# A change to a kernel

A Trainium2 kernel in raw Bass. Each change is traced through the code before it is run; then its result is given, and at the end why.

## The inputs

From the reference program:

~~~python
kernel_name = 'mk_adj_resnorm_d2_adj_r2_a4bab5'
_drawn_inputs = setup_inputs
def setup_inputs(seed: int=0):
    np.random.seed(seed)
    _w = jnp.asarray
    def _rec_inputs():
        import jax
        import jax.numpy as jnp
        _gk = jax.random.key(seed)
        x = -0.001003 + 1 * jax.random.normal(jax.random.fold_in(_gk, 1), (6144, 128), jnp.float32)
        _w = (1.0 + jnp.arange(6144, dtype=jnp.float32)) ** (-0.5)
        _w = _w / _w.mean()
        _pij = jnp.clip(0.000651042 * _w[:, None] * _w[None, :], 0.0, 1.0)
        _a = jax.random.uniform(jax.random.fold_in(_gk, 2), (6144, 6144)) < _pij
        adj = _a.astype(jnp.int32)
        return (x, adj)
    x, adj = _rec_inputs()
    def _L0_gnn_setup():
        import jax, jax.numpy as jnp
        import numpy as np
        M = 6144
        N = 6144
        D = 128
        TEMPERATURE = 0.07
        NEG_PAD = jnp.float32(-2 ** 32 + 1)
        key = jax.random.key(seed)
        k1, k2, k3, k4 = jax.random.split(key, 4)
        xx_anchor = jax.random.normal(k1, (M, D), dtype=jnp.float32)
        inp = jax.random.normal(k2, (N, D), dtype=jnp.float32)
        adj = (jax.random.uniform(k3, (M, N)) < 0.002).astype(jnp.int32)
        limit = jnp.sqrt(6.0 / (D + D)).astype(jnp.float32)
        weight = jax.random.uniform(k4, (D, D), minval=-limit, maxval=limit, dtype=jnp.float32)
        return {'xx_anchor': xx_anchor, 'input': inp, 'adj': adj, 'weight': weight}
    _L0_gnn_all = _L0_gnn_setup()
    _L0_gnn_in = {k: v for k, v in _L0_gnn_all.items() if k in ('input', 'weight')}
    del _L0_gnn_all
    def _L1_gnn_setup():
        import jax, jax.numpy as jnp
        import numpy as np
        N = 4096
        IN_F = 128
        OUT_F = 128
        ALPHA = 0.2
        NEG_INF = -9000000000000000.0
        key = jax.random.key(seed)
        k1, k2, k3, k4, k5 = jax.random.split(key, 5)
        mole_out = jax.random.normal(k1, (N, IN_F), dtype=jnp.float32)
        adj = jax.random.randint(k2, (N, N), 0, 2, dtype=jnp.int32)
        W = jax.random.normal(k3, (IN_F, OUT_F), dtype=jnp.float32) / np.sqrt(IN_F)
        a1 = jax.random.normal(k4, (OUT_F,), dtype=jnp.float32) / np.sqrt(2 * OUT_F)
        a2 = jax.random.normal(k5, (OUT_F,), dtype=jnp.float32) / np.sqrt(2 * OUT_F)
        return {'mole_out': mole_out, 'adj': adj, 'W': W, 'a1': a1, 'a2': a2}
    _L1_gnn_all = _L1_gnn_setup()
    _L1_gnn_in = {k: v for k, v in _L1_gnn_all.items() if k in ('W', 'a1', 'a2')}
    del _L1_gnn_all
    return {'x': x, 'adj': adj, 'L0_gnn_input': _L0_gnn_in['input'], 'L0_gnn_weight': _L0_gnn_in['weight'], 'L1_gnn_W': _L1_gnn_in['W'], 'L1_gnn_a1': _L1_gnn_in['a1'], 'L1_gnn_a2': _L1_gnn_in['a2']}
def setup_inputs(seed=0):
    import zlib
    import numpy as np
    out = dict(_drawn_inputs(seed))
    spreads = {}
    factors = {}
    for name, (base, spread) in spreads.items():
        noise = np.random.default_rng([zlib.crc32(name.encode()), seed]).standard_normal(out[name].shape)
        drawn = base * np.exp(spread * noise) if base else spread * noise
        out[name] = jnp.asarray(drawn.astype(out[name].dtype))
    for name, factor in factors.items():
        out[name] = (out[name] * factor).astype(out[name].dtype)
    return out
~~~

## The kernel

This version passes the check below. Parts that the changes do not touch are left out, as marked.

~~~python
import math
from contextlib import ExitStack
import concourse.bass as bass
from concourse import mybir
P = 128
CHUNK = 512
QUARTERS = 4
LAG = 3
PT_SLOTS = 4
PV_LAG = 2
PARTS = 8
PART_SLOTS = 4
TEMPERATURE = 0.07
SLOPE = 0.2
EPS = 1e-5
SPLIT_SCALE = 64.0
MASK_BIG = 2.0 ** 60
PROB_SHIFT = 14 * math.log(2.0)
ALU = mybir.AluOpType
ACT = mybir.ActivationFunctionType
AX_X = mybir.AxisListType.X
F32, F16, BF16 = mybir.dt.float32, mybir.dt.float16, mybir.dt.bfloat16
I32 = mybir.dt.int32
RMAX = bass.bass_isa.ReduceOp.max
def build(nc, x, adj, inp, w0, w1, a1, a2, edge_rows, out):
    N, D = x.shape
    NB = N // P
    C = N // CHUNK
    QW = N // QUARTERS
    QC = C // QUARTERS
    PB = NB // PARTS
    BPC = CHUNK // P
    NSB = 4
    P1_SLOTS = min(8, N // CHUNK)
    NG = N // CHUNK
    NPT = 2
    assert D == P and N % (QUARTERS * CHUNK) == 0
    EXP_SCALE = 1.0 / (TEMPERATURE * SPLIT_SCALE * SPLIT_SCALE)
    with ExitStack() as ctx:
        def sb(name, shape, dt):
            return ctx.enter_context(nc.sbuf_tensor(name, shape, dt))
        def sem(name):
            return ctx.enter_context(nc.semaphore(name))
        ident = sb("ident", [P, P], F32)
        late = sb("late", [P, 1024], F32)
        zT = sb("zT", [P, 2, N], F16)
        vals = sb("vals", [P, NB, 2 * P], F16)
        adj_sb = sb("adj_sb", [P, QUARTERS, QW], I32)
# ... lines 49 to 55 left out
        w0_sb, w0T, w1T = (x1T[:, i * P:(i + 1) * P] for i in range(3))
# ... lines 57 to 59 left out
        xq = sb("xq", [P, P], F32)
# ... lines 61 to 74 left out
        ps = ctx.enter_context(nc.psum_tensor("ps", [P, 8, CHUNK], F32))
        SCORE0, PT0, PV, MISC = 0, NSB, NSB + NPT, NSB + NPT + 1
        def scores_bank(c):
            return ps[:, SCORE0 + c % NSB, :]
        def row_chunk(par, c, w=CHUNK):
            return rows[:, par * N + c * w:par * N + (c + 1) * w]
        col_of = late[:, 0:5 * NB].rearrange("p (s b) -> p s b", s=5)
        E_OF, D_OF, R_OF = 1, 2, 4
# ... lines 83 to 97 left out
        def p1_slot(n):
            s = n % P1_SLOTS
            return p1[:, s * CHUNK:(s + 1) * CHUNK]
        def work_buf(i):
            return work[:, i * CHUNK:(i + 1) * CHUNK].rearrange("p (k d) -> p k d", d=P)
# ... lines 103 to 108 left out
        adj_in = [sem(f"adj_in{q}") for q in range(QUARTERS)]
        xq_in = sem("xq_in")
# ... lines 111 to 118 left out
        inpT_copied = sem("inpT_copied")
        z_made = sem("z_made")
        z_hi = sem("z_hi")
        z_lo = sem("z_lo")
        vals_hi = sem("vals_hi")
        vals_lo = sem("vals_lo")
        x_turned, xT_hi_set, xT_lo_set = sem("x_turned"), sem("xT_hi_set"), sem("xT_lo_set")
# ... lines 126 to 130 left out
        x1_turned, x1T_set = sem("x1_turned"), sem("x1T_set")
        mask_set = sem("mask_set")
        exp_set = sem("exp_set")
        scored, masked = sem("scored"), sem("masked")
        turned, pT_hi_set, pT_lo_set, pv_done = sem("turned"), sem("pT_hi_set"), sem("pT_lo_set"), sem("pv_done")
        edges_set, edges_out = sem("edges_set"), [sem(f"edges_out{q}") for q in range(QUARTERS)]
        edgesT_in = [sem(f"edgesT_in{i}") for i in range(PART_SLOTS)]
        s_part, s_all = sem("s_part"), sem("s_all")
# ... lines 139 to 151 left out
        ve4_set, rstd4_set, y_set, y_out = sem("ve4_set"), sem("rstd4_set"), sem("y_set"), [sem(f"y_out{i}") for i in range(2)]
        def after(eng, s, count):
            if not isinstance(count, int) or count > 0:
                eng.wait_ge(s, count)
        def alone(eng, s, count):
            if not isinstance(count, int):
                eng.to_reg(count)
            eng.wait_ge(ident_set, 1)
            eng.wait_ge(s, count)
        def at(k):
            return min(k, C - 1)
        def turn_of(t, c):
            return (1, c - LAG) if c >= LAG else (2, C - LAG + c)
        def tiles(eng, body):
            for t in range(4):
                body(t, t % 2, t)
            with eng.Fori(0, (NB - 6) // 2) as pair:
                for par in range(2):
                    body(2 * pair + 4 + par, par, None)
            for t in (NB - 2, NB - 1, NB, NB + 1):
                body(t, t % 2, t)
        def scores_of(known):
            return known is None or known < NB
        def turn_at(known, c):
            if known is None:
                return True
            off, _ = turn_of(known, c)
            return 0 <= known - off < NB
        def ends_tile(known):
            return known is None or known >= 2
        def groups(eng, body):
            for g in range(4):
                body(g, g % 2, g)
            with eng.Fori(0, (NG - 6) // 2) as pair:
                for par in range(2):
                    body(2 * pair + 4 + par, par, None)
            for g in (NG - 2, NG - 1, NG):
                body(g, g % 2, g)
        block = ctx.enter_context(nc.Block())
        @block.sync
        def _(sp):
            inp_rows = inp.rearrange("(b p) d -> p b d", p=P)
            sp.dma_start(w0_sb, w0).then_inc(weights_in, 16)
            sp.dma_start(w1_sb, w1).then_inc(weights_in, 16)
            sp.dma_start(a21[:, 1:2], a1.rearrange("(d a) -> d a", a=1)).then_inc(weights_in, 16)
            sp.dma_start(a21[:, 0:1], a2.rearrange("(d a) -> d a", a=1)).then_inc(weights_in, 16)
            for q in range(QUARTERS):
                b = NB // QUARTERS
                dst = rows[:, q * b * P:(q + 1) * b * P].rearrange("p (b d) -> p b d", d=P)
                sp.dma_start(dst, inp_rows[:, q * b:(q + 1) * b, :]).then_inc(inp_in[q], 16)
            def store_edges(t, q):
                alone(sp, edges_set, QUARTERS * t + q + 1)
                sp.dma_start(edge_rows[bass.ds(t * P, P), q * QW:(q + 1) * QW], edges[:, q, :]).then_inc(edges_out[q], 16)
            def load_tile(t, par, known):
                if scores_of(known):
                    after(sp, x_turned, t)
                    sp.dma_start(xq[:], x[bass.ds(t * P, P), :]).then_inc(xq_in, 16)
                    for q in range(QUARTERS):
                        after(sp, mask_set, QUARTERS * (t - 1) + q + 1 if known != 0 else 0)
                        sp.dma_start(adj_sb[:, q, :], adj[bass.ds(t * P, P), q * QW:(q + 1) * QW]).then_inc(adj_in[q], 16)
                        if known != 0:
                            store_edges(t - 1, q)
                if known == NB:
                    for q in range(QUARTERS):
                        store_edges(t - 1, q)
                if known is None or 1 <= known <= NB:
                    after(sp, x1_turned, t - 2)
                    sp.dma_start(xr[:, 1 - par, :], x[bass.ds((t - 1) * P, P), :]).then_inc(xr_in[1 - par], 16)
            tiles(sp, load_tile)
            for q in range(QUARTERS):
                sp.wait_ge(edges_out[q], 16 * NB)
            sp.wait_ge(masked, C * NB)
            def move_group(g, par, known):
                if known is None or known < NG:
                    for i in range(PARTS):
                        done = NB * g + (i - PART_SLOTS + 1) * PB
                        after(sp, p1_set, done)
                        sp.dma_start_transpose(edgesT[:, i % PART_SLOTS],
                                               edge_rows[bass.ds(g * CHUNK, CHUNK), i * PB * P:(i + 1) * PB * P]
                                               ).then_inc(edgesT_in[i % PART_SLOTS], 16)
                if known != 0:
                    after(sp, y_set, g)
                    sp.dma_start(out[bass.ds((g - 1) * CHUNK, CHUNK), :].rearrange("(k p) d -> p k d", p=P),
                                 y_w[:, 1 - par]).then_inc(y_out[1 - par], 16)
            groups(sp, move_group)
            for i in range(2):
                sp.wait_ge(y_out[i], 16 * NG // 2)
        @block.gpsimd
        def _(pool):
            nc.gpsimd.memset(ident[:], 0.0).then_inc(const_set, 1)
            nc.gpsimd.memset(consts[:], -0.5).then_inc(const_set, 1)
            pool.wait_ge(const_set, 2)
# ... lines 244 to 246 left out
            for q in range(QUARTERS):
                pool.wait_ge(inp_in[q], 16)
                nc.gpsimd.tensor_scalar(vals[:, q * b:(q + 1) * b, 0:P],
                                        rows[:, q * b * P:(q + 1) * b * P].rearrange("p (b d) -> p b d", d=P),
                                        SPLIT_SCALE, None, ALU.mult).then_inc(vals_hi, 1)
            def make_edges(t, q):
                after(pool, edges_out[q], 16 * t)
                alone(pool, mask_set, QUARTERS * t + q + 1)
                nc.gpsimd.tensor_scalar(edges[:, q, :], neg_mask[:, q, :], 1.0 / MASK_BIG, 1.0, ALU.mult,
                                        ALU.add).then_inc(edges_set, 1)
            for q in range(QUARTERS // 2):
                make_edges(0, q)
            def tile_rstd(t, par, known):
                ahead = known is None or known < NB - 1
                if scores_of(known):
                    for q in range(QUARTERS // 2, QUARTERS):
                        make_edges(t, q)
                if ahead:
                    make_edges(t + 1, 0)
                if ends_tile(known):
                    pool.wait_ge(ve_set, t - 1)
                    nc.gpsimd.tensor_tensor(small[:, 4:5], small[:, 3:4], consts[:, 0:1], ALU.pow).then_inc(rstd_set, 1)
                if ahead:
                    make_edges(t + 1, 1)
# ... lines 271 to 273 left out
            def group_side(g, par, known):
                if known is None or known < NG:
                    if known is None or known > 0:
                        pool.wait_ge(acc_done, g)
                    if known is None or known < NG - 2:
                        pool.wait_ge(r_set, 1)
                        nc.gpsimd.tensor_copy(r_stage[:], col_of[:, R_OF, bass.ds((g + 2) * BPC, BPC)])
                    pool.wait_ge(x1T_set, NB)
                    nc.gpsimd.tensor_copy(x1_stage, x1T[:, bass.ds(g * CHUNK, CHUNK)]).then_inc(x1_staged, 1)
                if known == NG:
                    pool.wait_ge(ve4_set, g)
                    nc.gpsimd.tensor_tensor(rstd4, ve4, consts[:], ALU.pow).then_inc(rstd4_set, 1)
                elif known != 0:
                    if known is None or known >= 2:
                        alone(pool, ex_set, g - 1)
                    alone(pool, h_set, g)
# ... lines 290 to 294 left out
                    pool.wait_ge(elu_set, g)
                    if known is None or known >= 2:
                        pool.wait_ge(y_set, g - 1)
                    nc.gpsimd.tensor_tensor(v_w, ex_w, x1r_w, ALU.add).then_inc(v_set, 1)
                    pool.wait_ge(ve4_set, g)
                    nc.gpsimd.tensor_tensor(rstd4, ve4, consts[:], ALU.pow).then_inc(rstd4_set, 1)
            groups(pool, group_side)
        @block.tensor
        def _(pe):
            pe.wait_ge(ident_set, 1)
            pe.wait_ge(weights_in, 64)
            nc.tensor.transpose(ps[:, MISC, 0:P], w0_sb, ident[:])
            nc.tensor.transpose(ps[:, MISC, P:2 * P], w1_sb, ident[:]).then_inc(wT_turned, 1)
            pe.wait_ge(wT_copied, 1)
            nc.tensor.matmul(ps[:, PV, 0:2], w1T, a21[:], start=True, stop=True).then_inc(wa_made, 1)
            def turn_inp(c):
                pe.wait_ge(inp_in[c // QC], 16)
                after(pe, inpT_copied, c - 1)
                for b in range(BPC):
                    mm = nc.tensor.transpose(ps[:, c % 2, b * P:(b + 1) * P],
                                             rows[:, (c * BPC + b) * P:(c * BPC + b + 1) * P], ident[:])
                mm.then_inc(inp_turned, 1)
            turn_inp(0)
            for c in range(C):
                if c + 1 < C:
                    turn_inp(c + 1)
                pe.wait_ge(inpT_copied, c + 1)
                after(pe, z_lo, c - 1)
                nc.tensor.matmul(ps[:, 2 + c % 2, :], w0T, row_chunk(1, c), start=True, stop=True).then_inc(z_made, 1)
            def turn_x(t, par):
                pe.wait_ge(xq_in, 16 * (t + 1))
                after(pe, x1T_set, t - 3)
                nc.tensor.transpose(ps[:, MISC, 0:P], xq[:], ident[:]).then_inc(x_turned, 1)
            turn_x(0, 0)
            pe.wait_ge(z_lo, C)
            pe.wait_ge(vals_lo, QUARTERS)
            pe.wait_ge(wa_copied, 1)
            def attend(t_of, bc):
                n = C * t_of + bc
                pe.wait_ge(pT_lo_set, n + 1)
                if bc == 0:
                    after(pe, att_out, t_of)
                acc = ps[:, PV, 0:2 * P]
                s = bc % PT_SLOTS
                for b in range(BPC):
                    jb = bc * BPC + b
                    cols = slice(b * P, (b + 1) * P)
                    nc.tensor.matmul(acc, pT_hi[:, s, cols], vals[:, jb, :], start=(jb == 0), stop=False,
                                     skip_group_check=True)
                    mm = nc.tensor.matmul(acc[:, P:2 * P], pT_lo[:, s, cols], vals[:, jb, 0:P], start=False,
                                          stop=(jb == NB - 1), skip_group_check=True)
                mm.then_inc(pv_done, 1)
            def tile_steps(t, par, known):
                for c in range(C):
                    if turn_at(known, c):
                        off, bc = turn_of(t, c)
                        pb = par if off == 2 else 1 - par
                        n = C * (t - off) + bc
                        pe.wait_ge(exp_set, C * (t - off) + bc + 1)
                        after(pe, pT_lo_set, n + 1 - NPT)
                        for b in range(BPC):
                            mm = nc.tensor.transpose(ps[:, PT0 + bc % NPT, b * P:(b + 1) * P],
                                                     rows[:, pb * N + bc * CHUNK + b * P:pb * N + bc * CHUNK + (b + 1) * P],
                                                     ident[:])
                        mm.then_inc(turned, 1)
                    if scores_of(known):
                        if c == 0:
                            pe.wait_ge(xT_lo_set, t + 1)
                        after(pe, masked, C * t + c + 1 - NSB)
                        cols = slice(c * CHUNK, (c + 1) * CHUNK)
                        nc.tensor.matmul(scores_bank(c), xT_hi[:, par, :], zT[:, 0, cols], start=True, stop=False)
                        nc.tensor.matmul(scores_bank(c), xT_hi[:, par, :], zT[:, 1, cols], start=False, stop=False)
                        nc.tensor.matmul(scores_bank(c), xT_lo[:, par, :], zT[:, 0, cols], start=False,
                                         stop=True).then_inc(scored, 1)
                    if c < PV_LAG:
                        if known is None or known >= 1 and turn_at(known - 1, C + c - PV_LAG):
                            off, bc = turn_of(t, C + c - PV_LAG)
                            attend(t - off - 1, bc)
                    elif turn_at(known, c - PV_LAG):
                        off, bc = turn_of(t, c - PV_LAG)
                        attend(t - off, bc)
                    if c == at(5) and (known is None or known < NB - 1):
                        turn_x(t + 1, 1 - par)
                    if c == at(11) and ends_tile(known):
                        pe.wait_ge(x1_set, t - 1)
                        pe.wait_ge(xT_lo_set, t + 2 if known is None else min(known + 2, NB))
                        nc.tensor.transpose(ps[:, MISC, P:2 * P], xr[:, par, :], ident[:]).then_inc(x1_turned, 1)
            tiles(pe, tile_steps)
            pe.wait_ge(x1T_set, NB)
            for jb in range(NB):
                after(pe, wh_copied[jb % 2], (jb - 4) // 2 + 1)
                nc.tensor.matmul(ps[:, 4 + jb % 4, 0:P + 2], x1T[:, jb * P:(jb + 1) * P], w1_wa,
                                 start=True, stop=True).then_inc(wh_made, 1)
            pe.wait_ge(mean_repd, 1)
            nc.tensor.matmul(ps[:, 3, 0:P], mean_rep, w1_sb, start=True, stop=True).then_inc(mean_made, 1)
            def spread_r(r_col, out_cols):
                return nc.tensor.transpose(out_cols, r_col.to_broadcast([P, P]), ident[:])
            pe.wait_ge(r_set, 1)
            for g in range(2):
                for k in range(BPC):
                    mm = spread_r(col_of[:, R_OF, g * BPC + k:g * BPC + k + 1], ps[:, 4 + g, k * P:(k + 1) * P])
                mm.then_inc(r_turned, 1)
            pe.wait_ge(mean_set, 1)
            pe.wait_ge(d_col, 1)
            def group_products(g, par, known):
                if known is not None and known >= NG:
                    return
                if known == 1:
                    pe.wait_ge(r0_spread, 1)
                    pe.wait_ge(r_spread, 1)
                after(pe, h1_set, g - 1)
                for n in range(NB):
                    if known == 0:
                        pe.wait_ge(vals1_set, n + 1)
                    pe.wait_ge(p1_set, NB * g + n + 1)
                    for k in range(BPC):
                        mm = nc.tensor.matmul(ps[:, 4 * par + k, 0:P + 1], p1_slot(n)[:, k * P:(k + 1) * P],
                                              vals1[:, n, 0:P + 1], start=(n == 0), stop=(n == NB - 1))
                    mm.then_inc(p1_used, 1)
                pe.wait_ge(x1_staged, g + 1)
                if known is None or known < NG - 2:
                    for k in range(BPC):
                        spread_r(r_stage[:, k:k + 1], ps[:, 4 * par + k, 3 * P:4 * P])
                for k in range(BPC):
                    mm = nc.tensor.transpose(ps[:, 4 * par + k, 2 * P:3 * P], x1_stage[:, k * P:(k + 1) * P], ident[:])
                mm.then_inc(acc_done, 1)
            groups(pe, group_products)
        @block.scalar
        def _(act):
            act.wait_ge(wT_turned, 1)
            nc.scalar.copy(w0T, ps[:, MISC, 0:P])
            nc.scalar.copy(w1T, ps[:, MISC, P:2 * P]).then_inc(wT_copied, 1)
            def inpT_out(c):
                act.wait_ge(inp_turned, c + 1)
                nc.scalar.copy(row_chunk(1, c), ps[:, c % 2, :]).then_inc(inpT_copied, 1)
            inpT_out(0)
            for c in range(C):
                if c + 1 < C:
                    inpT_out(c + 1)
                act.wait_ge(z_made, c + 1)
                nc.scalar.activation(zT[:, 0, c * CHUNK:(c + 1) * CHUNK], ps[:, 2 + c % 2, :], ACT.Copy,
                                     scale=SPLIT_SCALE).then_inc(z_hi, 1)
            def xT_high(t, par):
                act.wait_ge(x_turned, t + 1)
                nc.scalar.activation(xT_hi[:, par, :], ps[:, MISC, 0:P], ACT.Copy, scale=SPLIT_SCALE).then_inc(xT_hi_set, 1)
            xT_high(0, 0)
            def tile_steps(t, par, known):
                for c in range(C):
                    if c == LAG + PV_LAG and ends_tile(known):
                        act.wait_ge(pv_done, C * (t - 1))
                        after(act, u_set, t - 2)
                        nc.scalar.copy(att[:], ps[:, PV, 0:2 * P]).then_inc(att_out, 1)
                    if turn_at(known, c):
                        off, bc = turn_of(t, c)
                        n = C * (t - off) + bc
                        act.wait_ge(turned, n + 1)
                        after(act, pv_done, n + 1 - PT_SLOTS)
                        nc.scalar.copy(pT_hi[:, bc % PT_SLOTS, :], ps[:, PT0 + bc % NPT, :]).then_inc(pT_hi_set, 1)
                    if known is None or 1 <= known <= NB:
                        if c == 0:
                            act.wait_ge(bias_set, t)
                            after(act, sum_set, t - 2)
                        nc.scalar.activation(row_chunk(1 - par, c), row_chunk(1 - par, c), ACT.Exp,
                                             bias=exp_bias[:, 1 - par:2 - par], scale=EXP_SCALE,
                                             accum_out=part_sum[:, 1 - par, c:c + 1]).then_inc(exp_set, 1)
                    if c == at(5) and (known is None or known < NB - 1):
                        xT_high(t + 1, 1 - par)
                    if c == at(11) and ends_tile(known):
                        act.wait_ge(x1_turned, t - 1)
                        nc.scalar.activation(x1T[:, bass.ds((t - 2) * P, P)], ps[:, MISC, P:2 * P], ACT.Copy,
                                             accum_out=x1_sums[:, bass.ds(t - 2, 1)]).then_inc(x1T_set, 1)
            tiles(act, tile_steps)
            for jb in range(0, NB, 2):
                act.wait_ge(wh_made, jb + 1)
                nc.scalar.copy(vals1[:, jb, :], ps[:, 4 + jb % 4, 0:P + 2]).then_inc(wh_copied[0], 1)
            act.wait_ge(s1_clamped, 1)
            nc.scalar.activation(col_of[:, R_OF, :], col_of[:, 3, :], ACT.Exp, scale=-(1.0 - SLOPE)).then_inc(r_set, 1)
# ... lines 472 to 476 left out
            for jb in range(NB):
                nc.scalar.activation(vals1[:, jb, 0:P], vals1[:, jb, 0:P], ACT.Copy,
                                     scale=col_of[:, D_OF, jb:jb + 1]).then_inc(vals1_set, 1)
                if jb == NB // 2:
                    act.wait_ge(r_turned, 2)
                    nc.scalar.copy(r_all[:, CHUNK:2 * CHUNK], ps[:, 5, :]).then_inc(r_spread, 1)
            def group_end(g, par, known):
                if known == 0:
                    return
                act.wait_ge(acc_done, g)
                act.wait_ge(inv1_set, g)
                if known is None or known >= 2:
                    act.wait_ge(v_set, g - 1)
                for k in range(BPC):
                    nc.scalar.activation(h1_w[:, k, :], ps[:, 4 * (1 - par) + k, 0:P], ACT.Copy, scale=den[:, 2, k:k + 1])
                if known is None or known < NG - 1:
                    nc.scalar.copy(r_all[:, bass.ds((g + 1) * CHUNK, CHUNK)].rearrange("p (k d) -> p k d", d=P),
                                   ps[:, 4 * (1 - par):4 * (1 - par) + BPC, 3 * P:4 * P]).then_inc(r_spread, 1)
                nc.scalar.copy(x1r_w, ps[:, 4 * (1 - par):4 * (1 - par) + BPC, 2 * P:3 * P]).then_inc(h1_set, 1)
                act.wait_ge(hneg_set, g)
                nc.scalar.activation(ex_w, h1_w, ACT.Exp).then_inc(ex_set, 1)
            groups(act, group_end)
        @block.vector
        def _(dve):
            dve.wait_ge(ident_set, 1)
            dve.wait_ge(wa_made, 1)
            nc.vector.tensor_copy(w1_wa[:, P:P + 2], ps[:, PV, 0:2]).then_inc(wa_copied, 1)
            inp_v = rows[:, 0:N].rearrange("p (b d) -> p b d", d=P)
            for c in range(C):
                dve.wait_ge(z_hi, c + 1)
                cols = slice(c * CHUNK, (c + 1) * CHUNK)
                nc.vector.scalar_tensor_tensor(out=zT[:, 1, cols], in0=ps[:, 2 + c % 2, :], scalar=SPLIT_SCALE,
                                               in1=zT[:, 0, cols], op0=ALU.mult, op1=ALU.subtract).then_inc(z_lo, 1)
                if c % QC == 0:
                    b = slice(c // QC * (NB // QUARTERS), (c // QC + 1) * (NB // QUARTERS))
                    dve.wait_ge(vals_hi, c // QC + 1)
                    nc.vector.scalar_tensor_tensor(out=vals[:, b, P:2 * P], in0=inp_v[:, b, :], scalar=SPLIT_SCALE,
                                                   in1=vals[:, b, 0:P], op0=ALU.mult, op1=ALU.subtract).then_inc(vals_lo, 1)
            def xT_low(t, par):
                dve.wait_ge(xT_hi_set, t + 1)
                nc.vector.scalar_tensor_tensor(out=xT_lo[:, par, :], in0=ps[:, MISC, 0:P], scalar=SPLIT_SCALE,
                                               in1=xT_hi[:, par, :], op0=ALU.mult, op1=ALU.subtract).then_inc(xT_lo_set, 1)
            def make_mask(t, q, known):
                dve.wait_ge(adj_in[q], 16 * (t + 1))
                after(dve, masked, C * (t - 1) + (q + 1) * QC if known != 0 else 0)
                after(dve, edges_set, QUARTERS * (t - 1) + q + 1 if known != 0 else 0)
                nc.vector.tensor_scalar(neg_mask[:, q, :], adj_sb[:, q, :], 0.0, -MASK_BIG, ALU.is_le,
                                        ALU.mult).then_inc(mask_set, 1)
            xT_low(0, 0)
            dve.wait_ge(vals_lo, QUARTERS)
            for q in range(QUARTERS // 2):
                make_mask(0, q, 0)
            def tile_steps(t, par, known):
                for c in range(C):
                    if scores_of(known):
                        dve.wait_ge(mask_set, QUARTERS * t + c // QC + 1)
                        after(dve, turned, C * (t - 2) + c + 1 if known is None or known >= 2 else 0)
                        w = (c % QC) * CHUNK
                        if c == 0:
                            after(dve, max_set, t)
                        alone(dve, scored, C * t + c + 1)
                        nc.vector.tensor_tensor_reduce(row_chunk(par, c), scores_bank(c),
                                                       neg_mask[:, c // QC, w:w + CHUNK], 1.0, -3.0e38, ALU.add,
                                                       ALU.max, part_max[:, c:c + 1]).then_inc(masked, 1)
                    if turn_at(known, c):
                        off, bc = turn_of(t, c)
                        n = C * (t - off) + bc
                        dve.wait_ge(pT_hi_set, n + 1)
                        s = bc % PT_SLOTS
                        nc.vector.tensor_tensor(pT_lo[:, s, :], ps[:, PT0 + bc % NPT, :], pT_hi[:, s, :],
                                                ALU.subtract).then_inc(pT_lo_set, 1)
                    if c in (at(0), at(2)) and scores_of(known):
                        make_mask(t, 2 + c // 2, known)
                    if c in (at(4), at(10)) and (known is None or known < NB - 1):
                        make_mask(t + 1, c // 10, None)
                    if c == at(5) and (known is None or known < NB - 1):
                        xT_low(t + 1, 1 - par)
                    if ends_tile(known):
                        if c == at(3):
                            nc.vector.reduce_sum(small[:, 0:1], part_sum[:, par, :], AX_X).then_inc(sum_set, 1)
                            dve.wait_ge(sum_set, t - 1)
                            nc.vector.reciprocal(small[:, 1:2], small[:, 0:1]).then_inc(inv_set, 1)
                        if c == at(5):
                            dve.wait_ge(inv_set, t - 1)
                            nc.vector.tensor_scalar(small[:, 2:3], small[:, 1:2], 1.0 / SPLIT_SCALE, None,
                                                    ALU.mult).then_inc(scaled_set, 1)
                        if c == at(6):
                            dve.wait_ge(scaled_set, t - 1)
                            dve.wait_ge(att_out, t - 1)
                            dve.wait_ge(xr_in[par], 16 * (t // 2) if isinstance(t, int) else 8 * (t - par))
                            nc.vector.scalar_tensor_tensor(out=xr[:, par, :], in0=att[:, 0:P], scalar=small[:, 2:3],
                                                           in1=xr[:, par, :], op0=ALU.mult, op1=ALU.add).then_inc(u1_set, 1)
                        if c == at(7):
                            dve.wait_ge(u1_set, t - 1)
                            nc.vector.scalar_tensor_tensor(out=xr[:, par, :], in0=att[:, P:2 * P], scalar=small[:, 2:3],
                                                           in1=xr[:, par, :], op0=ALU.mult, op1=ALU.add).then_inc(u_set, 1)
                        if c == at(8):
                            dve.wait_ge(u_set, t - 1)
                            nc.vector.bn_stats(stats[:], xr[:, par, :]).then_inc(stats_set, 1)
                            alone(dve, stats_set, t - 1)
                            nc.vector.bn_aggr(moments[:], stats[:]).then_inc(moments_set, 1)
                        if c == at(8):
                            dve.wait_ge(moments_set, t - 1)
                            nc.vector.tensor_scalar(small[:, 3:4], moments[:, 1:2], EPS, None, ALU.add).then_inc(ve_set, 1)
                        if c == at(9):
                            dve.wait_ge(rstd_set, t - 1)
                            nc.vector.tensor_scalar(xr[:, par, :], xr[:, par, :], moments[:, 0:1], small[:, 4:5], ALU.subtract,
                                                    ALU.mult).then_inc(x1_set, 1)
                    if c == C - 1 and scores_of(known):
                        dve.wait_ge(masked, C * (t + 1))
# ... lines 587 to 591 left out
            tiles(dve, tile_steps)
            dve.wait_ge(x1T_set, NB)
            nc.vector.reduce_sum(mean_x1[:, 0:1], x1_sums[:], AX_X).then_inc(mean_sum, 1)
            dve.wait_ge(mean_sum, 1)
            nc.vector.tensor_scalar(mean_x1[:, 1:2], mean_x1[:, 0:1], 1.0 / N, None, ALU.mult).then_inc(mean_scaled, 1)
            dve.wait_ge(mean_scaled, 1)
            nc.vector.tensor_scalar(mean_rep, ident[:], 0.0, mean_x1[:, 1:2], ALU.mult, ALU.add).then_inc(mean_repd, 1)
            for jb in range(1, NB, 2):
                dve.wait_ge(wh_made, jb + 1)
# ... lines 601 to 608 left out
            nc.vector.tensor_scalar(col_of[:, 3, :], s1_col, s_top[:, 1:2], 0.0, ALU.add, ALU.max).then_inc(s1_clamped, 1)
            nc.vector.tensor_scalar(col_of[:, 0, :], s2_col, s_top[:, 1:2], None, ALU.subtract).then_inc(s2_shifted, 1)
            dve.wait_ge(r_turned, 1)
            nc.vector.tensor_copy(r_all[:, 0:CHUNK], ps[:, 4, :]).then_inc(r0_spread, 1)
            dve.wait_ge(d_set, 1)
            dve.wait_ge(s2_shifted, 1)
# ... lines 615 to 670 left out
            def group_weights(g, par, known):
# ... lines 672 to 677 left out
                for n in range(NB):
                    if active:
# ... lines 680 to 684 left out
                        nc.vector.scalar_tensor_tensor(out=p1_slot(n), in0=r_all[:, bass.ds(g * CHUNK, CHUNK)],
                                                       scalar=col_of[:, E_OF, n:n + 1], in1=edgesT[:, part % PART_SLOTS, n % PB, :],
                                                       op0=ALU.max, op1=ALU.mult).then_inc(p1_set, 1)
                    if known != 0:
                        group_end(g, par, known, n)
            groups(dve, group_weights)
def kernel(x, adj, L0_gnn_input, L0_gnn_weight, L1_gnn_W, L1_gnn_a1, L1_gnn_a2):
# ... lines 692 to 698 left out
    aps = [nc.dram_tensor(name, a.shape, mybir.dt.from_np(a.dtype), kind="ExternalInput").ap()
           for name, a in arrays.items()]
    out = nc.dram_tensor("out", arrays["x"].shape, F32, kind="ExternalOutput").ap()
    edge_rows = nc.dram_tensor("edge_rows", arrays["adj"].shape, BF16, kind="Internal").ap()
# ... lines 703 to 706 left out
~~~

## The check

Each version is built for the chip and then run in the instruction-level simulator with its race detector on. The run must end, and the outputs must be finite and agree with the reference within bounds. A version can fail by a data race, a semaphore race, a deadlock, NaN or inf, wrong values, a read of memory that it has not written, or a refusal by the build. The simulator fills memory that was never written with NaN and refuses most reads of bytes that still belong to an earlier tile. The race detector takes semaphore waits and drains, with what follows from them, as order. Queue order serves between TensorE's matmuls and transposes, except in the row-tile case below; on another engine it does not order a compute instruction's write after an earlier compute instruction's read, whatever the distance. It also counts as data races, when nothing orders them, two engines on one PSUM bank and 32-partition quadrant, reads included; two matmuls from different row tiles of one tiling mode into one bank and quadrant; and two Pool instructions in which different Q7 cores both read or both write the same 16 partitions, the cores being counted from each operand's start partition. A wait on an engine's compute instruction covers its earlier compute instructions. Most reads of SBUF or PSUM bytes last written under another tensor's name are refused, padding included.

## Change 1, to the kernel above

~~~diff
--- before.py
+++ after.py
@@ -10,6 +10,7 @@
 PV_LAG = 2
 PARTS = 8
 PART_SLOTS = 4
+Z_LEAD = 2
 TEMPERATURE = 0.07
 SLOPE = 0.2
 EPS = 1e-5
@@ -160,6 +161,10 @@
             eng.wait_ge(s, count)
         def at(k):
             return min(k, C - 1)
+        def x_step(known):
+            return at(10) if known == 0 else at(5)
+        def z_bank(c):
+            return ps[:, (PV, MISC)[c % 2], :]
         def turn_of(t, c):
             return (1, c - LAG) if c >= LAG else (2, C - LAG + c)
         def tiles(eng, body):
@@ -199,18 +204,20 @@
                 b = NB // QUARTERS
                 dst = rows[:, q * b * P:(q + 1) * b * P].rearrange("p (b d) -> p b d", d=P)
                 sp.dma_start(dst, inp_rows[:, q * b:(q + 1) * b, :]).then_inc(inp_in[q], 16)
+                if q == 0:
+                    sp.dma_start(xq[:], x[0:P, :]).then_inc(xq_in, 16)
+                sp.dma_start(adj_sb[:, q, :], adj[0:P, q * QW:(q + 1) * QW]).then_inc(adj_in[q], 16)
             def store_edges(t, q):
                 alone(sp, edges_set, QUARTERS * t + q + 1)
                 sp.dma_start(edge_rows[bass.ds(t * P, P), q * QW:(q + 1) * QW], edges[:, q, :]).then_inc(edges_out[q], 16)
             def load_tile(t, par, known):
-                if scores_of(known):
+                if scores_of(known) and known != 0:
                     after(sp, x_turned, t)
                     sp.dma_start(xq[:], x[bass.ds(t * P, P), :]).then_inc(xq_in, 16)
                     for q in range(QUARTERS):
-                        after(sp, mask_set, QUARTERS * (t - 1) + q + 1 if known != 0 else 0)
+                        after(sp, mask_set, QUARTERS * (t - 1) + q + 1)
                         sp.dma_start(adj_sb[:, q, :], adj[bass.ds(t * P, P), q * QW:(q + 1) * QW]).then_inc(adj_in[q], 16)
-                        if known != 0:
-                            store_edges(t - 1, q)
+                        store_edges(t - 1, q)
                 if known == NB:
                     for q in range(QUARTERS):
                         store_edges(t - 1, q)
@@ -307,28 +314,28 @@
             nc.tensor.transpose(ps[:, MISC, P:2 * P], w1_sb, ident[:]).then_inc(wT_turned, 1)
             pe.wait_ge(wT_copied, 1)
             nc.tensor.matmul(ps[:, PV, 0:2], w1T, a21[:], start=True, stop=True).then_inc(wa_made, 1)
+            def turn_x(t, par):
+                pe.wait_ge(xq_in, 16 * (t + 1))
+                after(pe, x1T_set, t - 3)
+                nc.tensor.transpose(ps[:, MISC, 0:P], xq[:], ident[:]).then_inc(x_turned, 1)
             def turn_inp(c):
                 pe.wait_ge(inp_in[c // QC], 16)
                 after(pe, inpT_copied, c - 1)
                 for b in range(BPC):
-                    mm = nc.tensor.transpose(ps[:, c % 2, b * P:(b + 1) * P],
+                    mm = nc.tensor.transpose(ps[:, PT0 + c % 2, b * P:(b + 1) * P],
                                              rows[:, (c * BPC + b) * P:(c * BPC + b + 1) * P], ident[:])
                 mm.then_inc(inp_turned, 1)
-            turn_inp(0)
-            for c in range(C):
-                if c + 1 < C:
-                    turn_inp(c + 1)
+            def make_z(c):
                 pe.wait_ge(inpT_copied, c + 1)
                 after(pe, z_lo, c - 1)
-                nc.tensor.matmul(ps[:, 2 + c % 2, :], w0T, row_chunk(1, c), start=True, stop=True).then_inc(z_made, 1)
-            def turn_x(t, par):
-                pe.wait_ge(xq_in, 16 * (t + 1))
-                after(pe, x1T_set, t - 3)
-                nc.tensor.transpose(ps[:, MISC, 0:P], xq[:], ident[:]).then_inc(x_turned, 1)
+                nc.tensor.matmul(z_bank(c), w0T, row_chunk(1, c), start=True, stop=True).then_inc(z_made, 1)
             turn_x(0, 0)
-            pe.wait_ge(z_lo, C)
-            pe.wait_ge(vals_lo, QUARTERS)
+            turn_inp(0)
             pe.wait_ge(wa_copied, 1)
+            pe.wait_ge(xT_lo_set, 1)
+            for c in range(Z_LEAD):
+                turn_inp(c + 1)
+                make_z(c)
             def attend(t_of, bc):
                 n = C * t_of + bc
                 pe.wait_ge(pT_lo_set, n + 1)
@@ -346,6 +353,12 @@
                 mm.then_inc(pv_done, 1)
             def tile_steps(t, par, known):
                 for c in range(C):
+                    if known == 0:
+                        if c + Z_LEAD + 1 < C:
+                            turn_inp(c + Z_LEAD + 1)
+                        if c + Z_LEAD < C:
+                            make_z(c + Z_LEAD)
+                        pe.wait_ge(z_lo, c + 1)
                     if turn_at(known, c):
                         off, bc = turn_of(t, c)
                         pb = par if off == 2 else 1 - par
@@ -373,7 +386,10 @@
                     elif turn_at(known, c - PV_LAG):
                         off, bc = turn_of(t, c - PV_LAG)
                         attend(t - off, bc)
-                    if c == at(5) and (known is None or known < NB - 1):
+                    if c == x_step(known) and (known is None or known < NB - 1):
+                        if known == 0:
+                            pe.wait_ge(z_lo, C)
+                            pe.wait_ge(vals_lo, C)
                         turn_x(t + 1, 1 - par)
                     if c == at(11) and ends_tile(known):
                         pe.wait_ge(x1_set, t - 1)
@@ -426,20 +442,26 @@
             nc.scalar.copy(w1T, ps[:, MISC, P:2 * P]).then_inc(wT_copied, 1)
             def inpT_out(c):
                 act.wait_ge(inp_turned, c + 1)
-                nc.scalar.copy(row_chunk(1, c), ps[:, c % 2, :]).then_inc(inpT_copied, 1)
-            inpT_out(0)
-            for c in range(C):
-                if c + 1 < C:
-                    inpT_out(c + 1)
+                nc.scalar.copy(row_chunk(1, c), ps[:, PT0 + c % 2, :]).then_inc(inpT_copied, 1)
+            def z_high(c):
                 act.wait_ge(z_made, c + 1)
-                nc.scalar.activation(zT[:, 0, c * CHUNK:(c + 1) * CHUNK], ps[:, 2 + c % 2, :], ACT.Copy,
+                nc.scalar.activation(zT[:, 0, c * CHUNK:(c + 1) * CHUNK], z_bank(c), ACT.Copy,
                                      scale=SPLIT_SCALE).then_inc(z_hi, 1)
             def xT_high(t, par):
                 act.wait_ge(x_turned, t + 1)
                 nc.scalar.activation(xT_hi[:, par, :], ps[:, MISC, 0:P], ACT.Copy, scale=SPLIT_SCALE).then_inc(xT_hi_set, 1)
             xT_high(0, 0)
+            inpT_out(0)
+            for c in range(Z_LEAD):
+                inpT_out(c + 1)
+                z_high(c)
             def tile_steps(t, par, known):
                 for c in range(C):
+                    if known == 0:
+                        if c + Z_LEAD + 1 < C:
+                            inpT_out(c + Z_LEAD + 1)
+                        if c + Z_LEAD < C:
+                            z_high(c + Z_LEAD)
                     if c == LAG + PV_LAG and ends_tile(known):
                         act.wait_ge(pv_done, C * (t - 1))
                         after(act, u_set, t - 2)
@@ -457,7 +479,7 @@
                         nc.scalar.activation(row_chunk(1 - par, c), row_chunk(1 - par, c), ACT.Exp,
                                              bias=exp_bias[:, 1 - par:2 - par], scale=EXP_SCALE,
                                              accum_out=part_sum[:, 1 - par, c:c + 1]).then_inc(exp_set, 1)
-                    if c == at(5) and (known is None or known < NB - 1):
+                    if c == x_step(known) and (known is None or known < NB - 1):
                         xT_high(t + 1, 1 - par)
                     if c == at(11) and ends_tile(known):
                         act.wait_ge(x1_turned, t - 1)
@@ -502,16 +524,16 @@
             dve.wait_ge(wa_made, 1)
             nc.vector.tensor_copy(w1_wa[:, P:P + 2], ps[:, PV, 0:2]).then_inc(wa_copied, 1)
             inp_v = rows[:, 0:N].rearrange("p (b d) -> p b d", d=P)
-            for c in range(C):
+            def z_low(c):
                 dve.wait_ge(z_hi, c + 1)
-                cols = slice(c * CHUNK, (c + 1) * CHUNK)
-                nc.vector.scalar_tensor_tensor(out=zT[:, 1, cols], in0=ps[:, 2 + c % 2, :], scalar=SPLIT_SCALE,
-                                               in1=zT[:, 0, cols], op0=ALU.mult, op1=ALU.subtract).then_inc(z_lo, 1)
-                if c % QC == 0:
-                    b = slice(c // QC * (NB // QUARTERS), (c // QC + 1) * (NB // QUARTERS))
-                    dve.wait_ge(vals_hi, c // QC + 1)
-                    nc.vector.scalar_tensor_tensor(out=vals[:, b, P:2 * P], in0=inp_v[:, b, :], scalar=SPLIT_SCALE,
-                                                   in1=vals[:, b, 0:P], op0=ALU.mult, op1=ALU.subtract).then_inc(vals_lo, 1)
+                nc.vector.scalar_tensor_tensor(out=zT[:, 1, c * CHUNK:(c + 1) * CHUNK], in0=z_bank(c), scalar=SPLIT_SCALE,
+                                               in1=zT[:, 0, c * CHUNK:(c + 1) * CHUNK], op0=ALU.mult,
+                                               op1=ALU.subtract).then_inc(z_lo, 1)
+            def vals_low(c):
+                b = slice(c * BPC, (c + 1) * BPC)
+                dve.wait_ge(vals_hi, c // QC + 1)
+                nc.vector.scalar_tensor_tensor(out=vals[:, b, P:2 * P], in0=inp_v[:, b, :], scalar=SPLIT_SCALE,
+                                               in1=vals[:, b, 0:P], op0=ALU.mult, op1=ALU.subtract).then_inc(vals_lo, 1)
             def xT_low(t, par):
                 dve.wait_ge(xT_hi_set, t + 1)
                 nc.vector.scalar_tensor_tensor(out=xT_lo[:, par, :], in0=ps[:, MISC, 0:P], scalar=SPLIT_SCALE,
@@ -523,11 +545,16 @@
                 nc.vector.tensor_scalar(neg_mask[:, q, :], adj_sb[:, q, :], 0.0, -MASK_BIG, ALU.is_le,
                                         ALU.mult).then_inc(mask_set, 1)
             xT_low(0, 0)
-            dve.wait_ge(vals_lo, QUARTERS)
-            for q in range(QUARTERS // 2):
-                make_mask(0, q, 0)
+            for c in range(Z_LEAD):
+                z_low(c)
+            make_mask(0, 0, 0)
             def tile_steps(t, par, known):
                 for c in range(C):
+                    if known == 0:
+                        if c + Z_LEAD < C:
+                            z_low(c + Z_LEAD)
+                        vals_low(c)
+                        dve.wait_ge(vals_lo, c + 1)
                     if scores_of(known):
                         dve.wait_ge(mask_set, QUARTERS * t + c // QC + 1)
                         after(dve, turned, C * (t - 2) + c + 1 if known is None or known >= 2 else 0)
@@ -545,11 +572,17 @@
                         s = bc % PT_SLOTS
                         nc.vector.tensor_tensor(pT_lo[:, s, :], ps[:, PT0 + bc % NPT, :], pT_hi[:, s, :],
                                                 ALU.subtract).then_inc(pT_lo_set, 1)
-                    if c in (at(0), at(2)) and scores_of(known):
-                        make_mask(t, 2 + c // 2, known)
-                    if c in (at(4), at(10)) and (known is None or known < NB - 1):
-                        make_mask(t + 1, c // 10, None)
-                    if c == at(5) and (known is None or known < NB - 1):
+                    if known == 0:
+                        if c in (2, 5, 8):
+                            make_mask(0, c // QC + 1, 0)
+                        elif c >= C - 2:
+                            make_mask(1, c - (C - 2), None)
+                    else:
+                        if c in (at(0), at(2)) and scores_of(known):
+                            make_mask(t, 2 + c // 2, known)
+                        if c in (at(4), at(10)) and (known is None or known < NB - 1):
+                            make_mask(t + 1, c // 10, None)
+                    if c == x_step(known) and (known is None or known < NB - 1):
                         xT_low(t + 1, 1 - par)
                     if ends_tile(known):
                         if c == at(3):
~~~

### Trace

1. Hunks in order.
- New constant `Z_LEAD = 2`.
- Helpers `x_step` (step 10 in tile 0, otherwise 5) and `z_bank` (PV for even c, MISC for odd c).
- SP prologue: the tile 0 loads of `xq` and `adj_sb` move between the `inp` loads (`xq_in`, `adj_in`); `load_tile` skips tile 0.
- PE prologue: `turn_x` first, `turn_inp` into banks PT0 and PT0+1, `make_z` into `z_bank`, two z chunks made ahead; the waits `z_lo, C` and `vals_lo, QUARTERS` leave the prologue.
- PE tile 0: the remaining `turn_inp`/`make_z` and a wait on `z_lo`; at `x_step`, waits for `z_lo, C` and `vals_lo, C` before `turn_x`.
- ACT: the same interleave for `inpT_out`/`z_high`; `xT_high(1)` at `x_step`.
- DVE: `z_low` and `vals_low` (one chunk each) interleaved; tile 0 masks at c = 2, 5, 8 and tile 1 masks at 10, 11; `xT_low(1)` at `x_step`.

2. Sizes. N = 6144 gives NB = 48, C = 12, QC = 3, BPC = 4. Banks: scores 0 to 3, PT0 = 4 and 5, PV = 6, MISC = 7. `at(10)` = min(10, 11) = 10.

3. SP loads. Is the early `xq`/`adj_sb` traffic counted correctly? The prologue raises `xq_in` to 16 and each `adj_in[q]` to 16. Tile 1 issues its `xq` load after `x_turned` 1, which follows a wait for `xq_in` 16, and each mask load after `mask_set` q+1, whose producer waited for `adj_in[q]` 16. No two loads on one of these semaphores are in flight together. `known != 0` is now the outer condition, so the tile 1 expression `QUARTERS * (t - 1) + q + 1` gives 1 to 4. These counts agree.

4. PSUM start-up. MISC holds the turned weights until `pe.wait_ge(wT_copied, 1)`, then x from `turn_x(0, 0)`. The first `make_z` to touch MISC is c = 1, after `pe.wait_ge(xT_lo_set, 1)`; `xT_low` waits `xT_hi_set`, so both readers are done. PV holds `wa` until `pe.wait_ge(wa_copied, 1)`, before `make_z(0)`. Banks 6 and 7 are clean at the hand-over.

5. z ring. `make_z(c)` waits `z_lo` c-1, meaning `z_low(c-2)` has finished with that bank, and `z_low` itself waits `z_hi`. Trips: c = 0 and 1 wait for no `z_lo`, c = 2 waits `z_lo` 1, c = 11 waits `z_lo` 10. `turn_inp(c)` waits `inpT_copied` c-1 for its PT bank: c = 2 needs 1, c = 11 needs 10. ACT and DVE never read chunk c in its z bank together because of the `z_hi` wait. The bank question closes on these waits.

6. Overwriting `rows`. In tile 0, step c, DVE writes score chunk c over inp chunk c. Its readers are `turn_inp(c)` (earlier on PE than the matmul that raises `scored` to c+1), Pool's `vals_hi` read (waited for in `vals_low`), and `vals_low(c)` itself, covered by `dve.wait_ge(vals_lo, c + 1)`. `row_chunk(1, c)`, holding inpT, is overwritten only in tile 1, behind matmuls after `make_z(c)`. All readers are ordered.

7. Masks. DVE step c needs `mask_set` c//QC+1: 1 at c = 0 (made in the prologue), 2 at c = 3 (made at 2), 3 at c = 6 (made at 5), 4 at c = 9 (made at 8). At c = 10, `make_mask(1, 0, None)` waits `adj_in[0]` 32, `masked` 3 and `edges_set` 1. SP reaches that load after `mask_set` 1, and Pool's `make_edges(0, 0)` needs only `mask_set` 1. DVE can pass that line.

8. Steady progress of tile 0. At PE step c: `turn_inp(c+3)`, `make_z(c+2)`, wait `z_lo` c+1, then scores c. ACT step c supplies `inpT_out(c+3)` and `z_high(c+2)`; DVE step c supplies `z_low(c+2)`, `vals_low(c)`, then the reduce after `scored` c+1. At c = 0 PE needs `z_lo` 1, from DVE's prologue; at c = 9 it needs `z_lo` 10, produced at DVE step 7. These waits form no cycle, and z finishes with `z_low(11)` at DVE step 9.

9. The new waits at `x_step`. PE at c = 10 runs `pe.wait_ge(z_lo, C)`, which step 9 of DVE satisfies, then `pe.wait_ge(vals_lo, C)`, which needs 12. Who produces the twelfth increment? The printed producer is `vals_low(c)`, one per DVE step of tile 0: after step 0 the count is 1, after step 5 it is 6, after step 10 it is 11. Number 12 is `vals_low(11)`, at the head of DVE step 11.

10. Can DVE reach step 11 without PE? Within DVE step 10, after the reduce and `make_mask(1, 0, None)`, comes `if c == x_step(known)` and `xT_low(1, 1)`, whose first line is `dve.wait_ge(xT_hi_set, t + 1)`, needing 2. That increment comes from `xT_high(1, 1)` at ACT step 10, behind `act.wait_ge(x_turned, t + 1)`, also 2. `x_turned` 2 is raised by `turn_x(1, 1)` on PE, which stands directly after `pe.wait_ge(vals_lo, C)`. Hence PE waits for DVE step 11, DVE at step 10 waits for ACT, and ACT waits for PE.

11. Could another increment break the cycle? The unmodified kernel waited for `vals_lo` at QUARTERS with exactly four printed increments, and the change replaces them with twelve. Part of `tile_steps` is left out, but the omitted DVE lines follow the `c == C - 1` test and come after step 10. Engines take their instructions in queue order, so DVE cannot pull `vals_low(11)` ahead of the stalled wait. The cycle stands on every schedule.

12. Remaining places. `attend` first reads `vals` in tile 1, after the `vals_lo` wait, so that dependence is covered. `x1T`, which holds `w0T`, is written first in tile 2, after the last `make_z`. The new operands keep their engines and memories: PSUM is touched by PE, ACT and DVE only.

13. Weighing. The bank hand-overs, row overwrites and masks close on named waits. The certain fault is the three-engine cycle in tile 0 at c = 10: `vals_lo` holds 11 while PE demands 12. The run is forecast to stop there, before any output is written.

Verdict before the run: it deadlocks (chance of passing: 3 in 100).

### Result

The version deadlocked.

~~~text
DeadlockException: Deadlock detected!
simulate(): machine quiescent with 20 timeline(s) still parked — deadlock:
  core 0 I-1180: parked on SemWait { wait: SyncWait { sync_type: semaphore, id: 124, ant_name: Some("vals_lo"), wait_mode: sem_ge_imm, wait_value: Some(12), wait_reg: None }, receive_overhead_ns: 12 }
  core 0 I-5545: parked on SemWait { wait: SyncWait { sync_type: semaphore, id: 125, ant_name: Some("x_turned"), wait_mode: sem_ge_imm, wait_value: Some(2), wait_reg: None }, receive_overhead_ns: 8 }
  core 0 I-6444: parked on SemWait { wait: SyncWait { sync_type: semaphore, id: 126, ant_name: Some("xT_hi_set"), wait_mode: sem_ge_imm, wait_value: Some(2), wait_reg: None }, receive_overhead_ns: 7 }
[cut]
~~~

## Trying a fix

Steps 9 and 10 found it: PE parks on `vals_lo` 12, ACT on `x_turned` 2 and DVE on `xT_hi_set` 2; the message is cut after these three. PE must pass `turn_x(1, 1)` first; only tile 1's `attend` needs `vals`, so the wait belongs at step 11.

~~~diff
--- before.py
+++ after.py
@@ -390,6 +390,7 @@
                         if known == 0:
                             pe.wait_ge(z_lo, C)
-                            pe.wait_ge(vals_lo, C)
                         turn_x(t + 1, 1 - par)
+                    if known == 0 and c == C - 1:
+                        pe.wait_ge(vals_lo, C)
                     if c == at(11) and ends_tile(known):
                         pe.wait_ge(x1_set, t - 1)
~~~

`turn_x(1, 1)` now needs only `z_lo` 12, met at DVE step 9, so ACT and DVE finish step 10. `vals_low(11)` then opens the moved wait before DVE needs `scored` 12. `attend(0, 0)` stays behind all twelve `vals_lo` increments, and no count changes. Code past this point has not yet run: a clash in the bank hand-over of PV or MISC, or a left-out alias of a buffer loaded early, could still show. Chance of passing: 88 in 100.

The patched version passed the check.

The pass confirms that the deadlock is gone; the patched version was not run on a chip. The patch cures the fault and gives up no part of the change. "only tile 1's `attend` needs `vals`" is too narrow: later tiles call `attend` too. "needs only `z_lo` 12" is false: `turn_x` also waits at `pe.wait_ge(xq_in, 16 * (t + 1))`. No run tested whether the moved wait is needed beside the `pT_lo_set` wait in `attend`.

## Why change 1 failed

A wait can open only if no increment that it counts stands behind a signal that the waiting engine has yet to send. Before the change, all four `vals_lo` increments came from the vector engine's prologue, ahead of anything that needs `turn_x(1, 1)`. A chip would be harmed too: the Trainium skill's page on debugging hangs names an unsatisfiable set of semaphore waits, and its PSUM page calls the scalar and vector queues strict FIFO.

The trace in hindsight. Steps 9 and 10 decided it, and both hold. Step 11 leaned on left-out lines of `tile_steps`, but only those after the printed `c == C - 1` test; the parked `vals_lo` wait confirms that no unseen increment filled the count. In step 7, "needs only `mask_set` 1" leaves out the wait on `ident_set` in `alone`; the vector engine waits for the same count at its start, so the conclusion stands. The patched version keeps the bank hand-overs, z ring, row overwrites and mask order of steps 4 to 7 unchanged, so its pass supports them in the simulator.

To carry over. When one-time work is spread over the steps of a loop, and a wait for its full count is placed inside that loop, find the step that makes the last increment and check that no engine must pass the waiting engine's later signal to reach it.
